# A change to a kernel

A Trainium2 kernel in raw Bass. Each change is traced through the code before it is run; then its result is given, and at the end why.

## The inputs

From the reference program:

~~~python
kernel_name = 'mk_gnn_resnorm_d2_gnn_r8_48f0ff'
~~~

The reference program's inputs, by name, type and shape:

~~~text
x: float32 [6250, 128]
src: int32 [206250]
dst: int32 [206250]
edge_attr_64: float32 [206250, 64]
L0_gnn_W_pre: float32 [320, 128]
L0_gnn_b_pre: float32 [128]
L0_gnn_W_post1: float32 [1664, 128]
L0_gnn_b_post1: float32 [128]
L0_gnn_W_post2: float32 [128, 128]
L0_gnn_b_post2: float32 [128]
L1_gnn_gcn_w: float32 [128, 128]
L1_gnn_gcn_b: float32 [128]
L1_gnn_gat_w: float32 [128, 256]
L1_gnn_att_src: float32 [2, 128]
L1_gnn_att_dst: float32 [2, 128]
L1_gnn_gat_b: float32 [128]
L1_gnn_ln_gamma: float32 [128]
L1_gnn_ln_beta: float32 [128]
~~~

## The kernel

This version passes the check below. Parts that the changes do not touch are left out, as marked.

~~~python
from contextlib import ExitStack
import concourse.bass as bass
from concourse import mybir
F32 = mybir.dt.float32
BF16 = mybir.dt.bfloat16
F16 = mybir.dt.float16
I32 = mybir.dt.int32
ALU = mybir.AluOpType
ACT = mybir.ActivationFunctionType
ds = bass.ds
N = 6250
E = 206250
# ... lines 13 to 24 stand in the diff
BIG = 1.0e30
EPS = 1e-5
WD = 6
DW = 30
# ... lines 29 to 37 left out
KW = 64 + W
GROUPS = [(g * 512, min(512, NP - g * 512)) for g in range((NP + 511) // 512)]
class Entry:
    def __init__(self, i, o):
        self.i, self.o = i, o
    def at(self, n=0):
        return self.i + (self.o + n)
    def slot(self, m):
        return self.o % m
    def uses(self, m, n=0):
        return (self.i + (self.o + m * (1 + n))) // m
    def first(self, m):
        return isinstance(self.i, int) and self.i + self.o < m
def pipeline(eng, T, U, D, stages):
    for i in range(D):
        for lag, f in stages:
            if i >= lag:
                f(Entry(i // U * U, i % U - lag))
    with eng.bass.Fori(D, T, U, engines=bass.OrderedEngineSet([eng.engine])) as i:
        for k in range(U):
            for lag, f in stages:
                f(Entry(i, k - lag))
    for k in range(D):
        for lag, f in stages:
            if k < lag:
                f(Entry(T, k - lag))
class Chain:
    def __init__(self, eng, sem):
        self.eng, self.sem, self.n = eng, sem, 0
# ... lines 67 to 69 left out
    def sync(self):
        self.eng.wait_ge(self.sem, self.n)
# ... lines 72 to 74 left out
def build(nc, d, out, upto=99):
    with ExitStack() as top:
        def sem(name):
            return top.enter_context(nc.semaphore(name))
        def sbt(stack, name, shape, dt=F32):
            return stack.enter_context(nc.sbuf_tensor(name, shape, dt))
        def pst(stack, name, shape, dt=F32):
            return stack.enter_context(nc.psum_tensor(name, shape, dt))
        def dram(name, shape, dt=F32):
            return nc.dram_tensor(name, shape, dt).ap()
        Atab = dram("Atab", [NP, 128])
        Btab = dram("Btab", [NP, 128])
        MM = dram("MM", [2, EP], BF16)
        MD = dram("MD", [NCH, 128, 12], I32)
        DF = dram("DF", [EP])
        TBI = dram("TBI", [2 * TMAX], I32)
        TBF = dram("TBF", [TMAX], F32)
        X1D = dram("X1D", [NP, 128])
        XS = dram("XS", [NP, 128])
        RPD = dram("RPD", [NP])
        VL = dram("VL", [EP + 384, 2])
        WTD = dram("WTD", [2, NR * 128])
        TAB = dram("TAB", [NP, 130])
        ADT = dram("ADT", [NP, 2])
        DQ = dram("DQ", [3, NP])
        DEG = dram("DEG", [NP])
        acc = sbt(top, "acc", [128, 5, NP])
        baseF = sbt(top, "baseF", [128, TMAX + 16])
        tb = sbt(top, "tb", [1, 2 * TMAX + 64], I32)
# ... lines 104 to 106 left out
        ones = sbt(top, "ones", [128, 128])
# ... lines 108 to 110 left out
        s_sync = sem("s_sync")
        s_pad = sem("s_pad")
        l_gw = sem("l_gw")
        with ExitStack() as ph:
# ... lines 115 to 118 left out
            dn = sbt(ph, "dn", [128, COLS], I32)
            dp = sbt(ph, "dp", [128, COLS], I32)
            mk = sbt(ph, "mk", [128, COLS], BF16)
# ... lines 122 to 136 stand in the diff
            pb = [pst(ph, f"pb{k}", [128, 512]) for k in range(2)]
            p_in = sem("p_in")
            p_idx = sem("p_idx")
            p_row = sem("p_row")
            p_c = sem("p_c")
# ... lines 142 to 156 left out
            p_fin = sem("p_fin")
            blk = ph.enter_context(nc.Block())
            @blk.sync
            def _(e):
                e.dma_start(wsd[:, 0, :], d["wpre"][0:128, :]).then_inc(p_in, 16)
                e.dma_start(wsd[:, 1, :], d["wpre"][128:256, :]).then_inc(p_in, 16)
                for k in range(2):
# ... lines 164 to 170 stand in the diff
                    for t, o in ((Atab, 0), (Btab, 128)):
                        e.dma_start(t[g * 640:(g + 1) * 640, :].rearrange("(b p) f -> p b f", p=128),
                                    stg[:, g % 2, :, o:o + 128]).then_inc(p_out[g % 2], 16)
# ... lines 174 to 176 left out
            def _(e):
                e.memset(ident[:, :], 0.0).then_inc(p_c, 1)
                e.wait_ge(p_c, 1)
                e.affine_select(out=ident[:, :], in_=ident[:, :], compare_op=ALU.not_equal, fill=1.0,
                                base=0, pattern=[[-1, 128]], channel_multiplier=1).then_inc(p_c, 1)
                e.memset(ones[:, :], 1.0).then_inc(p_c, 1)
                e.memset(onesb[:, :], 1.0).then_inc(p_c, 1)
                e.iota(iotaW[:, :], pattern=[[1, WB0]], base=0, channel_multiplier=0,
# ... lines 185 to 194 stand in the diff
                e.wait_ge(p_msk, 1)
                e.dma_start(MM[0, :].rearrange("(p t) -> p t", p=128), mk[:, :]).then_inc(p_fin, 16)
                e.dma_start(MM[1, :].rearrange("(p t) -> p t", p=128), mk2[:, :]).then_inc(p_fin, 16)
                e.dma_start(DF.rearrange("(p t) -> p t", p=128), dp[:, :].bitcast(F32)).then_inc(p_fin, 16)
                e.wait_ge(p_tab, 2)
                e.dma_start(TBI.rearrange("(k j p) -> p k j", k=2, p=128), tabi[:, :, :], allow_slow_non_contiguous=True).then_inc(p_fin, 16)
                e.dma_start(TBF.rearrange("(j p) -> p j", p=128), tabf[:, 1, :], allow_slow_non_contiguous=True).then_inc(p_fin, 16)
                e.wait_ge(p_fin, 80)
                e.dma_start(tb[0:1, 0:2 * TMAX], TBI.rearrange("(a n) -> a n", a=1)).then_inc(p_fin, 16)
                e.dma_start(baseF[:, 0:TMAX], TBF.partition_broadcast(128)).then_inc(p_fin, 16)
                e.wait_ge(p_fin, 112)
            @blk.tensor
            def _(e):
                e.wait_ge(p_in, 48)
                e.wait_ge(p_c, 3)
                for b in range(NB):
# ... lines 211 to 215 left out
                    e.matmul(t[:, 0:128], xb, wsd[:, 0, :], start=True, stop=True)
                    e.matmul(t[:, 128:256], xb, wsd[:, 1, :], start=True, stop=False)
                    e.matmul(t[:, 128:256], ones[:, :], bpre[:, :], start=False, stop=True).then_inc(p_mm, 1)
                    if b == 0:
                        e.wait_ge(p_rw, 1)
                        for k in range(2):
                            e.matmul(pb[k][:, 0:NCH], ones[0:1, :], rows[0:1, k, 0:NCH],
                                     start=True, stop=True).then_inc(p_bc, 1)
            @blk.scalar
            def _(e):
                for k in range(2):
                    e.dma_start(rowi[0:1, k, 0:NCH],
                                d["lin"][1:1 + EP].rearrange("(a c b) -> a c b", a=1, b=CH)[:, :, k * (CH - 1)],
                                allow_slow_non_contiguous=True).then_inc(p_row, 16)
                def chunks(g):
                    n = min(128, NCH - g * 128)
                    e.dma_start(mc[0:n, g % 2, :, :], d["meta"][g * 128:g * 128 + n, :, :]).then_inc(p_mc[g % 2], 16)
# ... lines 233 to 242 left out
                for g in range(4):
                    n = min(128, NCH - g * 128)
                    e.wait_ge(p_v, g + 1)
                    e.dma_start(VL[g * 128 * CH:(g * 128 + n) * CH, :].rearrange("(c x) k -> c x k", c=n),
                                vo[0:n, :, :]).then_inc(p_vo, 16)
                    e.dma_start(MD[g * 128:g * 128 + n, :, :], mc[0:n, g % 2, :, :]).then_inc(p_md, 16)
# ... lines 249 to 255 stand in the diff
                e.wait_ge(p_md, 64)
            @blk.vector
            def _(e):
                ch = Chain(e, p_d)
                R = lambda k: rows[0:1, k, 0:NCH]
                e.wait_ge(p_row, 32)
                ch(e.tensor_copy(R(1), rowi[0:1, 0, 0:NCH]))
                ch(e.tensor_copy(R(2), rowi[0:1, 1, 0:NCH]))
                ch(e.memset(R(6), 1.0))
                ch.sync()
                ch(e.tensor_tensor(rowi[0:1, 0, 0:NCH], R(2), R(1), ALU.subtract))
# ... lines 267 to 281 stand in the diff
                    ch(e.tensor_scalar(tb[0:1, TK + k:TK + k + 1], o, float(-TLESS), None, ALU.add))
# ... lines 283 to 313 stand in the diff
                ch.sync()
                e.tensor_copy(tabi[:, :, :], tabf[:, :, :]).then_inc(p_tab, 1)
                e.engine_nop().then_inc(p_tab, 1)
                e.wait_ge(p_idx, 32)
                ch(e.tensor_tensor(mk[:, :], dn[:, :], dp[:, :], ALU.is_equal))
                ch(e.tensor_tensor(mk2[:, :], dn[:, :], dp[:, :], ALU.not_equal))
                ch.sync()
                ch(e.tensor_scalar(mk2[:, :], mk2[:, :], BIG, None, ALU.mult))
                ch(e.tensor_copy(dp[:, :].bitcast(F32), dn[:, :]))
                ch.raises(p_msk)
                for g in range(4):
                    q, n = g % 2, min(128, NCH - g * 128)
# ... lines 326 to 329 left out
                    src = mc[0:n, q, :, 0:4].rearrange("c p s -> c s p")
                    dst = mc[0:n, q, :, 4:8].rearrange("c p s -> c s p")
                    part = lambda a: a.rearrange("c (s p) -> c s p", s=4)
                    ch(e.tensor_scalar(part(hl[0:n, 0, :]), src, 7, None, ALU.arith_shift_right))
                    ch(e.tensor_scalar(part(hl[0:n, 1, :]), src, 127, None, ALU.bitwise_and))
                    ch.sync()
                    ch(e.scalar_tensor_tensor(part(vo[0:n, :, 0]), dst, float(NB), part(hl[0:n, 0, :]), ALU.mult, ALU.add))
                    ch(e.tensor_copy(vo[0:n, :, 1], hl[0:n, 1, :]))
                    ch.sync()
                    eq = hl[0:n, 0, :].rearrange("c (p s) -> c p s", s=4)
                    ch(e.tensor_tensor(eq, mc[0:n, q, :, 4:8], mc[0:n, q, :, 8:12], ALU.is_equal))
                    ch.sync()
                    ch(e.scalar_tensor_tensor(mc[0:n, q, :, 8:12], eq, -65536.0, mc[0:n, q, :, 4:8],
                                              ALU.mult, ALU.add))
# ... lines 344 to 368 left out
def wait(e, s, v):
    if not isinstance(v, int) or v > 0:
        e.wait_ge(s, v)
def keep(e, regs, j, b):
    e.reg_mov(regs[j.slot(len(regs))], b)
    return b
def kept(e, regs, j):
    return e.snap(regs[j.slot(len(regs))], min_val=0, max_val=N)
def wait_sync(e, s, v, pad):
    e.wait_ge(s, v)
    e.sem_inc(pad, 1)
def load_T(e, tb, k):
# ... lines 381 to 386 stand in the diff
    sbt, pst = v["sbt"], v["pst"]
    used = []
    def sem(name):
        used.append(nc.alloc_semaphore(name=name))
        return used[-1]
    acc, baseF, tb = v["acc"], v["baseF"], v["tb"]
    ident, iotaW, nid, onesb = v["ident"], v["iotaW"], v["nid"], v["onesb"]
    Atab, Btab, MM, MD, DF = v["Atab"], v["Btab"], v["MM"], v["MD"], v["DF"]
    with ExitStack() as ph:
        ms = sbt(ph, "ms", [128, 4, 4], I32)
        md = sbt(ph, "md", [128, 4, 8], I32)
# ... lines 398 to 404 stand in the diff
        ohb = sbt(ph, "ohb", [128, 2, 4, W], BF16)
        ST = sbt(ph, "ST", [128, 2, 2, CH])
        BS = sbt(ph, "BS", [128, 2, 2, CH])
        SN = sbt(ph, "SN", [128, 128])
        Z = [pst(ph, f"Z{k}", [128, CH]) for k in range(2)]
        ET = [pst(ph, f"ET{k}", [128, CH]) for k in range(2)]
        SS = pst(ph, "SS", [128, 512])
        BK = [pst(ph, f"BK{k}", [128, CH]) for k in range(2)]
        TT = pst(ph, "TT", [128, 512])
# ... lines 414 to 424 stand in the diff
        s_p1 = sem("l_p1")
        s_d2 = sem("l_d2")
        s_r = sem("l_r")
# ... lines 428 to 432 left out
        s_d3 = sem("l_d3")
# ... lines 434 to 443 left out
        s_sync = v["s_sync"]
        blk = ph.enter_context(nc.Block())
        U, D = 4, 8
        @blk.sync
        def _(e):
            for k in range(4):
                e.dma_start(WB[0:64, k, :], d["wpre"][256:320, :]).then_inc(l_we, 16)
# ... lines 451 to 486 stand in the diff
                for s in range(4):
                    e.indirect_dma_start(G[:, k, s, :], None, Atab,
                                         bass.IndirectOffsetOnAxis(ap=ms[:, k, s:s + 1], axis=0)).then_inc(l_g[k], 16)
            pipeline(e, T, U, D, [(0, gather)])
        @blk.vector
        def _(e):
            e.memset(ST[:, :, :, :], 0.0).then_inc(s_i, 1)
            e.memset(SN[:, :], 0.0).then_inc(s_i, 1)
            e.wait_ge(s_i, 2)
# ... lines 496 to 502 stand in the diff
                                ALU.subtract, ALU.is_equal).then_inc(s_zr, 1)
            def d2(j):
                wait(e, s_p1, j.at(1))
                wait(e, l_g[j.slot(4)], 64 * j.uses(4))
                if not j.first(4):
                    wait(e, s_p2, j.at(-3))
                e.tensor_tensor(EE[:, j.slot(4), 1, :], Z[j.slot(2)][:, :],
# ... lines 510 to 516 stand in the diff
                                       baseF[:, ds(j.at(), 1)],
                                       md[:, k, :].unsqueeze(2).to_broadcast([128, 8, W]),
                                       ALU.add, ALU.is_equal).then_inc(s_oh, 1)
# ... lines 520 to 533 stand in the diff
                keep(e, regs, j, base_of(e, tb, j))
            def d4(j, S, n, lo, turn, s_out):
                b = kept(e, regs, j)
# ... lines 537 to 539 left out
                a = acc[:, lo:lo + n, ds(b, W)]
# ... lines 541 to 545 left out
            pipeline(e, T, U, D, [(4, base), (2, d2), (0, d1), (3, hot), (4, d3), (4, d4a), (6, d4b)])
        @blk.scalar
        def _(e):
            T = load_T(e, tb, 0)
            def a1(j):
# ... lines 551 to 555 left out
            def half(j):
                q = j.slot(2)
                wait(e, s_oh, j.at(1))
                if not j.first(2):
# ... lines 560 to 571 stand in the diff
                if not j.first(2):
                    wait(e, s_p4, j.at(-1))
                e.copy(BS[:, q, a, :], BK[a][:, :]).then_inc(s_a2[a], 1)
            def a2a(j):
                back(j, 0)
            def a2b(j):
                back(j, 1)
            def e1(j):
# ... lines 580 to 582 left out
                    wait(e, s_t1, j.at())
                e.copy(SN[0:2 * W, :], SS[0:2 * W, 0:128]).then_inc(s_e1, 1)
            def e2(j):
# ... lines 586 to 592 stand in the diff
            e.wait_ge(s_i, 2)
            T = load_T(e, tb, 0)
# ... lines 595 to 601 stand in the diff
                    mm = e.matmul(Z[q][:, s * 128:(s + 1) * 128], ZR[0:KW, k, s * 128:(s + 1) * 128], WB[0:KW, k, :],
                                  start=True, stop=True)
                mm.then_inc(s_p1, 1)
            def p2(j):
                q, k = j.slot(2), j.slot(4)
                wait(e, s_sq, j.at(1))
                if not j.first(2):
                    wait(e, s_d3, j.at(-1))
                for s in range(4):
                    mm = e.transpose(ET[q][:, s * 128:(s + 1) * 128], EE[:, k, 0, s * 128:(s + 1) * 128], ident[:, :])
                mm.then_inc(s_p2t, 1)
                wait(e, s_oh, j.at(1))
# ... lines 614 to 634 left out
            def t2(j):
                if j.o >= -2:
                    wait(e, s_e2, j.at(1))
                    wait(e, s_d4a, T)
                    wait(e, s_d4b, j.at())
                    e.transpose(TT[:, W:W + 128], SN[:, :], ident[:, :]).then_inc(s_t1, 1)
            def p3(j, a):
                q = j.slot(2)
                wait(e, s_d3, j.at(1))
                if not j.first(1):
                    wait(e, s_a2[a], j.at())
                for s in range(4):
                    mm = e.transpose(BK[a][:, s * 128:(s + 1) * 128], ST[:, q, a, s * 128:(s + 1) * 128], ident[:, :])
# ... lines 648 to 665 left out
def steps(n, stages, before=None):
# ... lines 667 to 680 left out
def phase_n1(nc, d, v):
    sbt, pst = v["sbt"], v["pst"]
    used = []
    def sem(name):
        used.append(nc.alloc_semaphore(name=name))
        return used[-1]
    acc, ident, ones, dinv = v["acc"], v["ident"], v["ones"], v["dinv"]
# ... lines 688 to 690 left out
    with ExitStack() as ph:
# ... lines 692 to 701 left out
        tmp = sbt(ph, "tmp1", [128, 4, 512])
# ... lines 703 to 754 left out
        def _(e):
# ... lines 756 to 762 left out
            def load(g):
# ... lines 764 to 773 left out
                e.dma_start(dq[:, g % 3, :, 0:n], DQ[:, c].partition_broadcast(128)).then_inc(n_q[g % 3], 16)
# ... lines 775 to 975 left out
def phase_sum(nc, d, v):
    sbt, pst = v["sbt"], v["pst"]
    used = []
    def sem(name):
        used.append(nc.alloc_semaphore(name=name))
        return used[-1]
    acc, ident, iotaW = v["acc"], v["ident"], v["iotaW"]
    XS, RPD, VL, WTD, tb, baseF = v["XS"], v["RPD"], v["VL"], v["WTD"], v["tb"], v["baseF"]
    s_sync, s_pool = v["s_sync"], v["s_pool"]
    with ExitStack() as ph:
# ... lines 986 to 996 left out
        jt = sbt(ph, "jt", [1, 4], I32)
        jf = sbt(ph, "jf", [1, 3])
        cf = sbt(ph, "cf", [1, TMAX])
        meta = sbt(ph, "metac", [128, 4, 12], I32)
# ... lines 1001 to 1008 left out
        before = rest[:, NB * DB:NB * DB + 4 * NR * RUN]
        R = before[:, 0:2 * NR * RUN].rearrange("p (g n) -> p g n", g=NR)
# ... lines 1011 to 1013 left out
        l_g = [v["sem"](f"c_g{k}") for k in range(4)]
        l_r = v["sem"]("c_r")
# ... lines 1016 to 1029 left out
        s_oh = sem("c_oh")
# ... lines 1031 to 1053 left out
        def _(e):
# ... lines 1055 to 1060 left out
            for k, t in enumerate(("gcnb", "gamma", "beta")):
                e.dma_start(v["gb"][:, k, :], d[t].partition_broadcast(128)).then_inc(v["l_gw"], 16)
            e.wait_ge(s_jt, 1)
            j0 = entry0(e)
            def load(x):
                k = x.slot(4)
                c = e.value_load(tb[0:1, ds(nth(e, j0, x), 1)], min_val=0, max_val=NCH - 1)
                if not x.first(4):
                    wait_sync(e, l_g[k], 64 * x.uses(4, -1), s_sync)
                    wait_sync(e, s_oh, x.at(-3), s_sync)
                e.dma_start(meta[:, k, :], d["meta"][ds(c, 1), :, :].rearrange("a p s -> (a p) s")).then_inc(l_mt[k], 16)
# ... lines 1072 to 1081 left out
        def _(e):
            e.iota(iotaD[:, :], pattern=[[1, WD * NB]], base=0, channel_multiplier=0,
                   allow_small_or_imprecise_dtypes=True).then_inc(s_io, 1)
            e.iota(iotaR[:, :], pattern=[[1, RUN]], base=0, channel_multiplier=0,
                   allow_small_or_imprecise_dtypes=True).then_inc(s_io, 1)
            e.iota(wb[:, :], pattern=[[128, NR]], base=0, channel_multiplier=1,
                   allow_small_or_imprecise_dtypes=True).then_inc(s_io, 1)
            def gather(x):
                k = x.slot(4)
                wait(e, l_mt[k], 16 * x.uses(4))
# ... lines 1092 to 1094 left out
                for s in range(4):
                    e.indirect_dma_start(G[:, k, s, :], None, XS,
                                         bass.IndirectOffsetOnAxis(ap=meta[:, k, s:s + 1], axis=0)).then_inc(l_g[k], 16)
            e.wait_ge(s_jt, 1)
            X = entries(e)
            gather(Entry(0, 0))
            gather(Entry(0, 1))
# ... lines 1102 to 1105 left out
            gather(Entry(0, 2))
            gather(Entry(0, 3))
            with e.bass.Fori(4, X, 4, engines=bass.OrderedEngineSet([e.engine])) as i:
                for o in range(4):
                    gather(Entry(i, o))
        @blk.vector
        def _(e):
# ... lines 1113 to 1116 left out
            ch(e.tensor_scalar(rr[:, :], rr[:, :], float(EP), None, ALU.min))
            ch.sync()
            ch(e.tensor_tensor(rc[0:1, 0, :], hi, lo, ALU.subtract))
            ch.sync()
            ch(e.tensor_scalar(rc[0:1, 1, :], rc[0:1, 0, :], float(RUN), FAR, ALU.is_le, ALU.mult))
            ch.sync()
            ch(e.tensor_tensor(rc[0:1, 0, :], rc[0:1, 1, :], lo, ALU.add))
            ch.sync()
            ch(e.tensor_reduce(jf[:, 0:1], rc[0:1, 0, :], mybir.AxisListType.X, ALU.min))
# ... lines 1126 to 1132 stand in the diff
            ch(e.tensor_scalar(cf[:, :], tb[0:1, 0:TMAX], float(CH), jf[:, 1:2], ALU.mult, ALU.is_lt))
            ch.sync()
            ch(e.tensor_reduce(jf[:, 2:3], cf[:, :], mybir.AxisListType.X, ALU.add))
            ch.sync()
            ch(e.tensor_scalar(jt[:, 0:1], jf[:, 2:3], float(TMAX - JN - 8), None, ALU.min))
            ch.sync()
            ch(e.tensor_tensor(jt[:, 1:2], tb[0:1, TK:TK + 1], jt[:, 0:1], ALU.subtract))
            ch.sync()
            ch(e.tensor_scalar(jt[:, 1:2], jt[:, 1:2], TLESS - JN + 3, None, ALU.add))
            ch.sync()
            ch(e.tensor_scalar(jt[:, 1:2], jt[:, 1:2], 2, 2, ALU.arith_shift_right, ALU.arith_shift_left))
            ch.sync()
            ch(e.tensor_scalar(jt[:, 1:2], jt[:, 1:2], 4, None, ALU.max))
            ch.raises(s_jt)
            ch(e.tensor_scalar(wt[0:1, 1, 0:NW], lo, -1.0, jf[:, 1:2], ALU.mult, ALU.add))
            ch(e.tensor_copy(wt[0:1, 0, 0:NW], lo))
            ch.sync()
            ch(e.tensor_scalar(wt[0:1, 1, 0:NW], wt[0:1, 1, 0:NW], 0.0, float(RUN), ALU.max, ALU.min))
# ... lines 1151 to 1155 left out
            ch(e.tensor_scalar(wb[:, :], wb[:, :], float(WD * NB), None, ALU.mult))
            for g in range(NR):
                ch(e.tensor_scalar(mr[:, g, :], iotaR[:, :], wc[:, 1, g:g + 1], -FAR, ALU.is_ge, ALU.mult))
            ch.sync()
            j0, X = entry0(e), entries(e)
            e.sem_inc(s_ot, 2)
            def pair(k, t, w):
                e.tensor_scalar(O1[:, k, t, :], iotaD[:, 0:128], VA[:, 1, t, ds(w, 1)], None, ALU.is_equal)
                return e.tensor_scalar(O2[:, k, t, :], iotaD[:, :], VA[:, 0, t, ds(w, 1)], None, ALU.is_equal)
            def total(at, k, n, added):
                wait(e, s_ap, n)
                wait(e, s_ad, added)
                a = acc[:, 1, ds(at, DB)]
                e.tensor_tensor(a, a, OT[k][:, 0:DB], ALU.add).then_inc(s_ot, 1)
            def onehot(x):
                k = x.slot(4)
                wait(e, l_mt[k], 16 * x.uses(4))
                if not x.first(4):
                    wait(e, s_mm, x.at(-3))
                e.scalar_tensor_tensor(oh[:, k, :, :], iotaW[:, 0:W].unsqueeze(1).to_broadcast([128, 4, W]),
                                       baseF[:, ds(nth(e, j0, x), 1)],
                                       meta[:, k, 4:8].unsqueeze(2).to_broadcast([128, 4, W]),
                                       ALU.add, ALU.is_equal).then_inc(s_oh, 1)
# ... lines 1179 to 1233 left out
        def _(e):
            e.sem_inc(s_ap, 2)
            e.wait_ge(s_jt, 1)
            X = entries(e)
# ... lines 1238 to 1243 left out
            def gathered(x):
                k, q = x.slot(4), x.slot(2)
                wait(e, s_oh, x.at(1))
                wait(e, l_g[k], 64 * x.uses(4))
# ... lines 1248 to 1290 left out
def phase_gcn(nc, d, v):
    sem, sbt, pst = v["sem"], v["sbt"], v["pst"]
    acc, ident, ones, dinv = v["acc"], v["ident"], v["ones"], v["dinv"]
    TAB, ADT = v["TAB"], v["ADT"]
    NG = len(GROUPS)
    with ExitStack() as ph:
        gw, gwT, at, gb, w = v["gw"], v["gwT"], v["at"], v["gb"], v["l_gw"]
# ... lines 1298 to 1306 left out
        Q = [pst(ph, f"Q{k}", [128, 512]) for k in range(2)]
# ... lines 1308 to 1471 left out
def phase_gat(nc, d, v):
    sem, sbt, pst = v["sem"], v["sbt"], v["pst"]
    acc, baseF, tb, iotaW = v["acc"], v["baseF"], v["tb"], v["iotaW"]
    ident, ones, TAB, ADT = v["ident"], v["ones"], v["TAB"], v["ADT"]
    with ExitStack() as ph:
        meta = sbt(ph, "metat", [128, 8, 12], I32)
# ... lines 1478 to 1502 left out
        l_g = [sem(f"g_g{k}") for k in range(8)]
# ... lines 1504 to 1528 left out
        s_sync = v["s_sync"]
        blk = ph.enter_context(nc.Block())
        U, D = 8, 8
        @blk.sync
        def _(e):
            T = load_T(e, tb, 1)
            def load(j):
# ... lines 1536 to 1538 left out
                if not j.first(8):
                    wait_sync(e, l_g[k], before[0], s_sync)
                    for s in (s_nq, s_a1, s_lt0):
                        wait_sync(e, s, before[1], s_sync)
                e.dma_start(meta[:, k, :], d["meta"][ds(c, 1), :, :].rearrange("a p s -> (a p) s")).then_inc(l_mt[k], 16)
                e.dma_start(ad[:, k, :], ADT[ds(b, W), :].rearrange("(a n) h -> a (n h)", a=1).to_broadcast([2, 2 * W])).then_inc(l_mt[k], 16)
            pipeline(e, T, U, D, [(0, load)])
        @blk.gpsimd
        def _(e):
            T = load_T(e, tb, 1)
            def gather(j):
                k = j.slot(8)
                wait(e, l_mt[k], 32 * j.uses(8))
# ... lines 1552 to 1554 left out
                for s in range(4):
                    e.indirect_dma_start(G[:, k, s, :], None, TAB,
                                         bass.IndirectOffsetOnAxis(ap=meta[:, k, s:s + 1], axis=0)).then_inc(l_g[k], 16)
            pipeline(e, T, U, D, [(0, gather)])
        @blk.vector
        def _(e):
# ... lines 1561 to 1564 left out
            T = load_T(e, tb, 1)
            base = {}
            regs = [e.alloc_register(f"g_base{k}") for k in range(8)]
# ... lines 1568 to 1570 left out
            def window(j):
# ... lines 1572 to 1574 left out
                e.tensor_scalar(iob[:, q, :], iotaW[:, 0:W], baseF[:, ds(j.at(), 1)], None, ALU.add).then_inc(s_iob, 1)
            def outside(j):
                k, q = j.slot(8), j.slot(2)
                wait(e, l_mt[k], 32 * j.uses(8))
# ... lines 1579 to 1584 left out
            def masked(j):
                k, q = j.slot(8), j.slot(2)
                wait(e, l_g[k], 64 * j.uses(8))
# ... lines 1588 to 1595 left out
            def highest(j):
                q = j.slot(2)
                wait(e, s_t1, j.at(1))
                e.tensor_reduce(lt[:, q, 0:1], MT[q][:, 0:256], mybir.AxisListType.X, ALU.max).then_inc(s_mx, 1)
            def score(j):
                k, q = j.slot(8), j.slot(2)
                wait(e, l_mt[k], 32 * j.uses(8))
                wait(e, s_mx, j.at(1))
                e.tensor_tensor(lt[:, q, 1:2], lt[:, q, 0:1], ad[:, k, :], ALU.add).then_inc(s_lt0, 1)
            def leak_score(j):
# ... lines 1606 to 1609 left out
                e.scalar_tensor_tensor(lt[:, q, 2:3], lt[:, q, 1:2], 0.2, lt[:, q, 1:2], ALU.mult, ALU.max).then_inc(s_lt, 1)
# ... lines 1611 to 1624 left out
            def step_max(j):
# ... lines 1626 to 1629 left out
                e.tensor_tensor(df[:, q, :].rearrange("p (n h) -> p h n", h=2), L(base[0]),
                                ln[:, q, 0, :].rearrange("p (n h) -> p h n", h=2), ALU.subtract).then_inc(s_df, 1)
            def leak(j):
                q = j.slot(2)
                wait(e, s_a1, j.at(1))
                e.scalar_tensor_tensor(TE[:, q, :], TE[:, q, :], 0.2, TE[:, q, :], ALU.mult, ALU.max).then_inc(s_lk, 1)
# ... lines 1636 to 1651 left out
        def _(e):
            T = load_T(e, tb, 1)
            def a1(j):
                k, q = j.slot(8), j.slot(2)
                wait(e, s_mx, j.at(1))
                wait(e, l_mt[k], 32 * j.uses(8))
# ... lines 1658 to 1665 left out
            def keep_max(j):
                b = base_of(e, tb, j)
                wait(e, s_df, j.at(1))
                e.copy(acc[0:1, 3:5, ds(b, W)], ln[:, j.slot(2), 0, :].rearrange("p (n h) -> p h n", h=2)).then_inc(s_st, 1)
# ... lines 1670 to 1689 left out
        def _(e):
            e.wait_ge(s_i, 4)
            T = load_T(e, tb, 1)
# ... lines 1693 to 1740 left out
def phase_n3(nc, d, v, out):
    sem, sbt, pst = v["sem"], v["sbt"], v["pst"]
    acc, ident, X1D = v["acc"], v["ident"], v["X1D"]
    NG, NB, R = len(GROUPS), NP // 128, 3
    with ExitStack() as ph:
# ... lines 1746 to 1787 left out
        def _(e):
# ... lines 1789 to 1791 left out
            for k, t in enumerate(("gatb", "gamma", "beta")):
                e.dma_start(gb[:, k, :], d[t].partition_broadcast(128)).then_inc(w, 16)
# ... lines 1794 to 1931 left out
def lay_out(x, src, dst, edge_attr_64, np):
    pad = EP - E
    src = np.concatenate([np.asarray(src), np.zeros(pad, np.int32)])
# ... lines 1935 to 1978 left out
~~~

## The check

Each version is built for the chip and then run in the instruction-level simulator with its race detector on. The run must end, and the outputs must be finite and agree with the reference within bounds. A version can fail by a data race, a semaphore race, a deadlock, NaN or inf, wrong values, a read of memory that it has not written, or a refusal by the build. The simulator fills memory that was never written with NaN and refuses most reads of bytes that still belong to an earlier tile.

## Change 1, to the kernel above

~~~diff
--- before.py
+++ after.py
@@ -13,12 +13,13 @@
 NP = 6400
 NB = NP // 128
 CH = 512
-NCH = (E + CH - 1) // CH
+NPR = (E + 2 * CH - 1) // (2 * CH)
+NCH = 2 * NPR
 EP = NCH * CH
 COLS = EP // 128
 W = 32
 WB0 = 64
-TMAX = 640
+TMAX = 896
 TJ = TMAX // 128
 TK = 2 * TMAX + 24
 TLESS = 64
@@ -122,15 +123,17 @@
             mk2 = sbt(ph, "mk2", [128, COLS], BF16)
             rows = sbt(ph, "rows", [1, 7, NCH + 1])
             rowi = sbt(ph, "rowi", [1, 2, NCH + 1], I32)
-            ob = sbt(ph, "ob", [128, 2, NCH])
-            iotaC = sbt(ph, "iotaC", [128, NCH])
+            ob = sbt(ph, "ob", [128, 2, NPR])
+            iotaC = sbt(ph, "iotaC", [128, NPR])
             tcol = sbt(ph, "tcol", [128, TJ])
             mc = sbt(ph, "mc", [128, 2, 128, 12], I32)
             hl = sbt(ph, "hl", [128, 2, CH], I32)
             vo = sbt(ph, "vo", [128, CH, 2])
             vp = sbt(ph, "vp", [128, 6])
-            tmp = sbt(ph, "tmp", [128, 2, NCH])
-            cols = sbt(ph, "cols", [128, 6])
+            pf = vo[:, 0:NCH, 0]
+            tmp = sbt(ph, "tmp", [128, 2, NPR])
+            cols = sbt(ph, "cols", [128, 7])
+            odd = sbt(ph, "odd", [128, 1], I32)
             tabf = sbt(ph, "tabf", [128, 2, TJ])
             tabi = sbt(ph, "tabi", [128, 2, TJ], I32)
             pw = [pst(ph, f"pw{k}", [128, 512]) for k in range(4)]
@@ -164,7 +167,7 @@
                     c = slice(k * NP // 2, (k + 1) * NP // 2)
                     e.dma_start(xT[:, c], d["xT"][:, c]).then_inc(p_x[k], 16)
                     if k == 0:
-                        e.wait_ge(p_c, 9)
+                        e.wait_ge(p_c, 10)
                         e.dma_start(bpre[0:1, :], d["bpre"].rearrange("(a n) -> a n", a=1)).then_inc(p_in, 16)
                 for g in range(NB // 5):
                     e.wait_ge(p_ev, 5 * (g + 1))
@@ -185,10 +188,11 @@
                        allow_small_or_imprecise_dtypes=True).then_inc(p_c, 1)
                 e.iota(cols[:, 5:6], pattern=[[0, 1]], base=0, channel_multiplier=1,
                        allow_small_or_imprecise_dtypes=True).then_inc(p_c, 1)
-                e.iota(iotaC[:, :], pattern=[[1, NCH]], base=0, channel_multiplier=0,
+                e.iota(iotaC[:, :], pattern=[[1, NPR]], base=0, channel_multiplier=0,
                        allow_small_or_imprecise_dtypes=True).then_inc(p_c, 1)
                 e.iota(tcol[:, :], pattern=[[128, TJ]], base=0, channel_multiplier=1,
                        allow_small_or_imprecise_dtypes=True).then_inc(p_c, 1)
+                e.iota(odd[:, :], pattern=[[0, 1]], base=0, channel_multiplier=1).then_inc(p_c, 1)
                 e.memset(bpre[:, :], 0.0).then_inc(p_c, 1)
                 e.memset(vp[:, :], -1.0).then_inc(p_c, 1)
                 e.memset(acc[:, 1:5, :], 0.0).then_inc(p_z, 1)
@@ -249,7 +253,7 @@
                     if g < 2:
                         e.wait_ge(p_md, 16 * (g + 1))
                         chunks(g + 2)
-                e.wait_ge(p_c, 10)
+                e.wait_ge(p_c, 11)
                 e.dma_start(VL[EP:EP + 384, :].rearrange("(p k) x -> p (k x)", k=3), vp[:, :]).then_inc(p_vp, 16)
                 e.wait_ge(p_vp, 16)
                 e.wait_ge(p_vo, 64)
@@ -267,15 +271,18 @@
                 ch.sync()
                 ch(e.tensor_scalar(rowi[0:1, 1, 0:NCH], rowi[0:1, 0, 0:NCH], 5, None, ALU.arith_shift_right))
                 ch.sync()
-                ch(e.tensor_scalar(R(4), rowi[0:1, 1, 0:NCH], 1.0, None, ALU.add))
-                ch.sync()
-                ch(e.tensor_tensor_scan(R(5), R(6), R(4), 0.0, ALU.mult, ALU.add))
-                ch.sync()
-                ch(e.tensor_tensor(R(0), R(5), R(4), ALU.subtract))
+                Q = lambda k: rows[0:1, k, 0:NPR]
+                ch(e.tensor_tensor(Q(3), rowi[0:1, 1, 0:NCH:2], rowi[0:1, 1, 1:NCH:2], ALU.max))
+                ch.sync()
+                ch(e.tensor_scalar(Q(4), Q(3), 2.0, 2.0, ALU.mult, ALU.add))
+                ch.sync()
+                ch(e.tensor_tensor_scan(Q(5), Q(6), Q(4), 0.0, ALU.mult, ALU.add))
+                ch.sync()
+                ch(e.tensor_tensor(Q(0), Q(5), Q(4), ALU.subtract))
                 ch.sync()
                 for k, m in ((0, 2), (1, 3)):
                     o = rowi[0:1, 0, k:k + 1]
-                    ch(e.tensor_scalar(o, rows[0:1, 5, NCH - 1:NCH], float(2 ** m - 1), None, ALU.add))
+                    ch(e.tensor_scalar(o, rows[0:1, 5, NPR - 1:NPR], float(2 ** m - 1), None, ALU.add))
                     ch.sync()
                     ch(e.tensor_scalar(o, o, m, m, ALU.arith_shift_right, ALU.arith_shift_left))
                     ch.sync()
@@ -283,31 +290,41 @@
                 ch.sync()
                 e.engine_nop().then_inc(p_rw, 1)
                 e.wait_ge(p_bc, 2)
-                e.wait_ge(p_c, 8)
+                e.wait_ge(p_c, 9)
                 ch(e.tensor_scalar(cols[:, 4:5], cols[:, 5:6], float(WB0), float(-WB0), ALU.is_ge, ALU.mult))
                 ch.sync()
                 ch(e.tensor_tensor(nid[:, :], cols[:, 5:6], cols[:, 4:5], ALU.add))
-                ch(e.tensor_copy(ob[:, 0, :], pb[0][:, 0:NCH]))
-                ch(e.tensor_copy(ob[:, 1, :], pb[1][:, 0:NCH]))
+                ch(e.tensor_copy(ob[:, 0, 0:NPR], pb[0][:, 0:NPR]))
+                ch(e.tensor_copy(pf[:, :], pb[1][:, 0:NCH]))
+                ch(e.tensor_scalar(odd[:, :], odd[:, :], 1, None, ALU.bitwise_and))
+                ch.sync()
+                ch(e.tensor_copy(cols[:, 6:7], odd[:, :]))
+                ch(e.tensor_tensor(tmp[:, 0, 0:NPR], pf[:, 1:NCH:2], pf[:, 0:NCH:2], ALU.subtract))
+                ch.sync()
+                ch(e.tensor_scalar(tmp[:, 0, 0:NPR], tmp[:, 0, 0:NPR], float(-W // 2), None, ALU.add))
+                ch.sync()
+                ch(e.scalar_tensor_tensor(ob[:, 1, 0:NPR], tmp[:, 0, 0:NPR], cols[:, 6:7], pf[:, 0:NCH:2],
+                                          ALU.mult, ALU.add))
                 ch.sync()
                 for j in range(TJ):
                     t = tcol[:, j:j + 1]
-                    ch(e.tensor_scalar(tmp[:, 0, :], ob[:, 0, :], t, None, ALU.is_le))
+                    ch(e.tensor_scalar(tmp[:, 0, 0:NPR], ob[:, 0, 0:NPR], t, None, ALU.is_le))
                     ch.sync()
-                    ch(e.tensor_reduce(cols[:, 0:1], tmp[:, 0, :], mybir.AxisListType.X, ALU.add))
+                    ch(e.tensor_reduce(cols[:, 0:1], tmp[:, 0, 0:NPR], mybir.AxisListType.X, ALU.add))
                     ch.sync()
                     ch(e.tensor_scalar(tabf[:, 0, j:j + 1], cols[:, 0:1], -1.0, None, ALU.add))
                     ch.sync()
-                    ch(e.tensor_scalar(tmp[:, 0, :], iotaC[:, :], tabf[:, 0, j:j + 1], None, ALU.is_equal))
+                    ch(e.tensor_scalar(tmp[:, 0, 0:NPR], iotaC[:, 0:NPR], tabf[:, 0, j:j + 1], None, ALU.is_equal))
                     ch.sync()
                     for k in range(2):
-                        ch(e.tensor_tensor(tmp[:, 1, :], tmp[:, 0, :], ob[:, k, :], ALU.mult))
+                        ch(e.tensor_tensor(tmp[:, 1, 0:NPR], tmp[:, 0, 0:NPR], ob[:, k, 0:NPR], ALU.mult))
                         ch.sync()
-                        ch(e.tensor_reduce(cols[:, 1 + k:2 + k], tmp[:, 1, :], mybir.AxisListType.X, ALU.add))
+                        ch(e.tensor_reduce(cols[:, 1 + k:2 + k], tmp[:, 1, 0:NPR], mybir.AxisListType.X, ALU.add))
                         ch.sync()
                     ch(e.tensor_tensor(cols[:, 3:4], t, cols[:, 1:2], ALU.subtract))
                     ch.sync()
-                    ch(e.tensor_scalar(cols[:, 4:5], cols[:, 3:4], float(W), cols[:, 2:3], ALU.mult, ALU.add))
+                    ch(e.tensor_scalar(cols[:, 4:5], cols[:, 3:4], float(W // 2), cols[:, 2:3], ALU.mult, ALU.add))
+                    ch(e.tensor_scalar(tabf[:, 0, j:j + 1], tabf[:, 0, j:j + 1], 2.0, cols[:, 6:7], ALU.mult, ALU.add))
                     ch.sync()
                     ch(e.tensor_scalar(tabf[:, 1, j:j + 1], cols[:, 4:5], float(N), None, ALU.min))
                     ch.sync()
@@ -381,6 +398,11 @@
     return e.value_load(tb[0:1, TK + k:TK + k + 1], min_val=NCH - TLESS, max_val=TMAX - TLESS) + TLESS
 def chunk_of(e, tb, j):
     return e.value_load(tb[0:1, ds(j.at(), 1)], min_val=0, max_val=NCH - 1)
+def pair_of(e, tb, j):
+    return e.value_load(tb[0:1, ds(j.at(), 1)], min_val=0, max_val=NCH - 2)
+def wait_pair(e, s, j, n):
+    if j.o % 2 == 0:
+        e.wait_ge(s[j.slot(4) // 2], n * j.uses(4))
 def base_of(e, tb, j):
     return e.value_load(tb[0:1, ds(j.at() + TMAX, 1)], min_val=0, max_val=N)
 def phase_l0(nc, d, v):
@@ -398,7 +420,7 @@
         ZR = sbt(ph, "ZR", [128, 4, CH])
         WB = sbt(ph, "WB", [128, 4, 128])
         dstb = sbt(ph, "dstb", [128, 4, CH])
-        mm2 = sbt(ph, "mm2", [128, 4, 2, CH], BF16)
+        mm2 = sbt(ph, "mm2", [128, 2, 2, 2 * CH], BF16)
         G = sbt(ph, "G", [128, 4, 4, 128])
         EE = sbt(ph, "EE", [128, 4, 2, CH])
         oh = sbt(ph, "oh", [128, 4, 8, W])
@@ -414,11 +436,11 @@
         S1v = TT[:, 0:3 * W].rearrange("p (a n) -> p a n", a=3)
         S2v = TT[:, 3 * W:5 * W].rearrange("p (a n) -> p a n", a=2)
         l_we = sem("l_we")
-        l_ms = [sem(f"l_ms{k}") for k in range(4)]
-        l_md = [sem(f"l_md{k}") for k in range(4)]
-        l_in = [sem(f"l_in{k}") for k in range(4)]
-        l_db = [sem(f"l_db{k}") for k in range(4)]
-        l_m = [sem(f"l_m{k}") for k in range(4)]
+        l_ms = [sem(f"l_ms{k}") for k in range(2)]
+        l_md = [sem(f"l_md{k}") for k in range(2)]
+        l_in = [sem(f"l_in{k}") for k in range(2)]
+        l_db = [sem(f"l_db{k}") for k in range(2)]
+        l_m = [sem(f"l_m{k}") for k in range(2)]
         l_g = [v["sem"](f"l_g{k}") for k in range(4)]
         s_zr = sem("l_zr")
         s_oh = sem("l_oh")
@@ -451,36 +473,42 @@
             T = load_T(e, tb, 0)
             regs = [e.alloc_register(f"l_chunk{k}") for k in range(4)]
             def loads(j):
-                c, b = keep(e, regs, j, chunk_of(e, tb, j)), base_of(e, tb, j)
-                k = j.slot(4)
-                e0 = c * CH
-                src = (d["meta"][ds(c, 1), :, 0:4].rearrange("a p s -> (a p) s"), d["eft"][:, ds(e0, CH)],
-                       Btab[ds(b, W), :], DF[ds(e0, CH)].partition_broadcast(W))
-                gathered, done = 64 * j.uses(4, -1), j.at(-3)
+                if j.o % 2:
+                    return
+                o = Entry(j.i, j.o + 1)
+                c = keep(e, regs, j, pair_of(e, tb, j))
+                bases = base_of(e, tb, j), base_of(e, tb, o)
+                k, e0, done = j.slot(4), c * CH, j.at(-2)
+                r = k // 2
+                two = slice(k, k + 2)
                 if not j.first(4):
-                    wait_sync(e, l_g[k], gathered, s_sync)
-                e.dma_start(ms[:, k, :], src[0]).then_inc(l_ms[k], 16)
+                    wait_sync(e, l_g[k], 64 * j.uses(4, -1), s_sync)
+                    wait_sync(e, l_g[k + 1], 64 * j.uses(4, -1), s_sync)
+                e.dma_start(ms[:, two, :], d["meta"][ds(c, 2), :, 0:4].rearrange("a p s -> p a s")).then_inc(l_ms[r], 16)
                 if not j.first(4):
                     wait_sync(e, s_p1, done, s_sync)
-                e.dma_start(ZR[0:64, k, :], src[1]).then_inc(l_in[k], 16)
-                e.dma_start(WB[64:KW, k, :], src[2]).then_inc(l_in[k], 16)
+                e.dma_start(ZR[0:64, two, :].rearrange("p a n -> p (a n)"), d["eft"][:, ds(e0, 2 * CH)]).then_inc(l_in[r], 16)
+                for h in range(2):
+                    e.dma_start(WB[64:KW, k + h, :], Btab[ds(bases[h], W), :]).then_inc(l_in[r], 16)
                 if not j.first(4):
                     wait_sync(e, s_zr, done, s_sync)
-                e.dma_start(dstb[64:KW, k, :], src[3]).then_inc(l_db[k], 16)
+                e.dma_start(dstb[64:KW, two, :].rearrange("p a n -> p (a n)"),
+                            DF[ds(e0, 2 * CH)].partition_broadcast(W)).then_inc(l_db[r], 16)
             def load_dst(j):
+                if j.o % 2:
+                    return
                 k = j.slot(4)
-                c = e.snap(regs[k], min_val=0, max_val=NCH - 1)
-                src = MD[ds(c, 1), :, 4:12].rearrange("a p s -> (a p) s")
+                c = e.snap(regs[k], min_val=0, max_val=NCH - 2)
                 if not j.first(4):
-                    wait_sync(e, s_oh, j.at(-3), s_sync)
-                e.dma_start(md[:, k, :], src).then_inc(l_md[k], 16)
+                    wait_sync(e, s_oh, j.at(-2), s_sync)
+                e.dma_start(md[:, k:k + 2, :], MD[ds(c, 2), :, 4:12].rearrange("a p s -> p a s")).then_inc(l_md[k // 2], 16)
             pipeline(e, T, U, D, [(0, loads), (2, load_dst)])
         @blk.gpsimd
         def _(e):
             T = load_T(e, tb, 0)
             def gather(j):
                 k = j.slot(4)
-                wait(e, l_ms[k], 16 * j.uses(4))
+                wait_pair(e, l_ms, j, 16)
                 if not j.first(4):
                     wait(e, s_d2, j.at(-3))
                 e.sem_inc(s_pool, 1)
@@ -496,7 +524,7 @@
             T = load_T(e, tb, 0)
             def d1(j):
                 k = j.slot(4)
-                wait(e, l_db[k], 16 * j.uses(4))
+                wait_pair(e, l_db, j, 16)
                 if not j.first(4):
                     wait(e, s_p1, j.at(-3))
                 e.tensor_scalar(ZR[64:KW, k, :], dstb[64:KW, k, :], baseF[64:KW, ds(j.at(), 1)], nid[64:KW, 0:1],
@@ -510,7 +538,7 @@
                                 G[:, j.slot(4), :, :].rearrange("p s f -> p (s f)"), ALU.add).then_inc(s_d2, 1)
             def hot(j):
                 k = j.slot(4)
-                wait(e, l_md[k], 16 * j.uses(4))
+                wait_pair(e, l_md, j, 16)
                 if not j.first(4):
                     wait(e, s_p4, j.at(-3))
                 e.scalar_tensor_tensor(oh[:, k, :, :], iotaW[:, 0:W].unsqueeze(1).to_broadcast([128, 8, W]),
@@ -520,14 +548,14 @@
             def d3(j):
                 k, q = j.slot(4), j.slot(2)
                 wait(e, s_p2t, j.at(1))
-                wait(e, l_m[k], 16 * j.uses(4))
+                wait_pair(e, l_m, j, 16)
                 if not j.first(2):
                     wait(e, s_p3[1], j.at(-1))
                 if not j.first(1):
                     wait(e, s_d3, j.at())
-                e.tensor_tensor_scan(ST[:, q, 0, :], mm2[:, k, 0, :], ET[q][:, :], ST[:, 1 - q, 0, CH - 1:CH],
+                e.tensor_tensor_scan(ST[:, q, 0, :], mm2[:, k // 2, 0, ds(k % 2 * CH, CH)], ET[q][:, :], ST[:, 1 - q, 0, CH - 1:CH],
                                      ALU.mult, ALU.max)
-                e.tensor_tensor_scan(ST[:, q, 1, :], mm2[:, k, 1, :], ET[q][:, :], ST[:, 1 - q, 1, CH - 1:CH],
+                e.tensor_tensor_scan(ST[:, q, 1, :], mm2[:, k // 2, 1, ds(k % 2 * CH, CH)], ET[q][:, :], ST[:, 1 - q, 1, CH - 1:CH],
                                      ALU.max, ALU.min).then_inc(s_d3, 1)
             regs = [e.alloc_register(f"l_base{k}") for k in range(4)]
             def base(j):
@@ -560,12 +588,14 @@
                     wait(e, s_t1, j.at(-1))
                 e.copy(ohb[:, q, :, :], oh[:, j.slot(4), 0:4, :]).then_inc(s_a1, 1)
             def masks(j):
-                c = chunk_of(e, tb, j)
-                k = j.slot(4)
+                if j.o % 2:
+                    return
+                c = pair_of(e, tb, j)
+                r = j.slot(4) // 2
                 if not j.first(4):
-                    wait(e, s_d3, j.at(-3))
+                    wait(e, s_d3, j.at(-2))
                     e.sem_inc(s_pad, 1)
-                e.dma_start(mm2[:, k, :, :], MM[:, ds(c * CH, CH)].partition_broadcast(128)).then_inc(l_m[k], 16)
+                e.dma_start(mm2[:, r, :, :], MM[:, ds(c * CH, 2 * CH)].partition_broadcast(128)).then_inc(l_m[r], 16)
             def back(j, a):
                 q = j.slot(2)
                 wait(e, s_p3[a], j.at(1))
@@ -586,7 +616,7 @@
                 wait(e, s_p4, j.at(1))
                 wait(e, s_t1, j.at(2))
                 e.copy(SN[2 * W:4 * W, :], SS[2 * W:4 * W, 0:128]).then_inc(s_e2, 1)
-            pipeline(e, T, U, D, [(4, e1), (1, masks), (2, a1), (6, e2), (5, a2a), (5, a2b), (3, half)])
+            pipeline(e, T, U, D, [(4, e1), (2, a1), (2, masks), (6, e2), (5, a2a), (5, a2b), (3, half)])
         @blk.tensor
         def _(e):
             e.wait_ge(l_we, 64)
@@ -595,7 +625,7 @@
             def p1(j):
                 q, k = j.slot(2), j.slot(4)
                 wait(e, s_zr, j.at(1))
-                wait(e, l_in[k], 32 * j.uses(4))
+                wait_pair(e, l_in, j, 48)
                 if not j.first(2):
                     wait(e, s_d2, j.at(-1))
                 for s in range(4):
@@ -1126,7 +1156,7 @@
             ch.sync()
             ch(e.tensor_tensor(jt[:, 2:3], jf[:, 0:1], rr[0:1, NW:NW + 1], ALU.min))
             ch.sync()
-            ch(e.tensor_scalar(jt[:, 3:4], jt[:, 2:3], 9, 9, ALU.arith_shift_right, ALU.arith_shift_left))
+            ch(e.tensor_scalar(jt[:, 3:4], jt[:, 2:3], 10, 10, ALU.arith_shift_right, ALU.arith_shift_left))
             ch.sync()
             ch(e.tensor_copy(jf[:, 1:2], jt[:, 3:4]))
             ch.sync()
~~~

### Trace

1. Hunks, in order.
- Constants: NPR and NCH become pair-based. TMAX goes 640→896, which moves TJ, TK, `baseF`, `tb` and `cf`.
- First-phase buffers: `ob`, `iotaC` and `tmp` become NPR wide, `pf` is a view of `vo`, `cols` gets 7 columns and `odd` is new.
- `p_c` waits: 9→10, 10→11 and 8→9, with one more iota.
- Vector prologue: pair maxima, scan over NPR, odd/even base selection, table with parity.
- Helpers `pair_of` and `wait_pair`.
- l0: `mm2` reshaped; `l_ms`, `l_md`, `l_in`, `l_db`, `l_m` shrink to two semaphores each.
- Loads, gathers, masks, d1, hot, d3 and p1 use pairs; `masks` moves to lag 2.
- phase_sum: shift 9→10.

2. Constants. E = 206250, and 206250/1024 = 201.4, so NPR = 202, NCH = 404 (was 403), EP = 206848, COLS = 1616. `pb[k][:, 0:NCH]` holds 404 fp32, under the 512 of a bank. TK = 1816 and `tb` has 1856 columns, so `TK + 1` fits. TJ = 7.

3. `p_c` counts. The Pool order is ident memset, affine_select, ones, onesb, iotaW, cols, iotaC, tcol, odd, bpre, vp. That gives odd = 9, bpre = 10, vp = 11. The waits 9 (vector), 10 (sync) and 11 (scalar) match these positions.

4. Table arithmetic. `Q(4)` = 2·max + 2, so every pair offset is even. For even t the base is (t−off)·16 + B0. For odd t it is (t−off)·16 + B0 + (B1−B0−16) = (t−off−1)·16 + B1. Parity of t is parity of the partition, since `tcol` steps 128. The chunk is 2·pair + odd. Total for all-zero spans: 404, rounded to 404 and 408. The values are consistent.

5. Does `pf` in `vo` clash with the later write of `vo`? The pf reads are vector instructions followed by `ch.sync()`, and `part(vo[...])` is written by the same engine long after. No DMA touches `vo` before `p_v`. Closed.

6. Who writes all of `rows[0:1, 0, 0:NCH]` before TensorE reads it? TensorE still issues `e.matmul(pb[k][:, 0:NCH], ones[0:1, :], rows[0:1, k, 0:NCH]`, with k = 0 and 1. Row 1 is filled by `R(1)`. Row 0 is now written only by `ch(e.tensor_tensor(Q(0), Q(5), Q(4), ALU.subtract))`, columns 0..201. The hunks cover that stretch whole, and no other line writes `R(0)`. Columns 202..403 are therefore never written and hold NaN. The vector copy takes only `pb[0][:, 0:NPR]`, so the outputs stay clean, yet the matmul does read unwritten memory. This is a run-time fault.

7. l0 pair semaphores. For j = 0, slot 0, r = 0: `l_in[0]` receives 16 for ZR plus 2×16 for WB = 48, and `wait_pair(e, l_in, j, 48)` wants 48·1. For j = 2, slot 2, `l_in[1]` reaches 48. For j = 4, uses = 2, so 96 is wanted. Odd entries skip the wait, but the even entry before them on the same engine has waited for the pair. The reload at j = 4 waits `s_p1 >= j.at(-2)` = 2, meaning entries 0 and 1 are done, and both `l_g[0]` and `l_g[1]` at 64. Counts close.

8. `masks` at lag 2. Loading entry 4 waits `s_d3 >= 2`; d3 runs at lag 4 on VectorE and needs `l_m` of its own pair, entries 0 and 1, loaded earlier. `e.snap(regs[k])` in `load_dst` uses even slots, which `keep` wrote two stages earlier. After `loads` at j = 2 only slot 2 is rewritten, so slot 0 survives. No cycle appears.

9. Interleaving A0, B0, A1, B1 changes the scan carry `ST[:, 1 - q, 0, CH - 1:CH]` when a chunk spans 32 nodes or more. At 33 edges per node 512 edges span about 16 nodes if destinations are evenly spread, so this would rarely matter. The drawn data are not printed; left as a secondary question.

10. phase_sum: rounding down to 1024 aligns with pairs, so all entries with chunk below the boundary precede the rest. That fits the count in `cf`.

11. Space. The top-level growth is (912−656)·4 = 1024 bytes for `baseF` and (1856−1344)·4 = 2048 for `tb`. A `[1, n]` tensor reserves its bytes on all partitions. Does l0 still fit? Per partition:
- `acc` 5·6400·4 = 128000; `baseF` 3648; `tb` 7424; `ones` 512. Sum 139584.
- `ms` 64, `md` 128, `ZR` 8192, `WB` 2048, `dstb` 8192, `mm2` 2·2·1024·2 = 8192, `G` 8192, `EE` 16384, `oh` 4096, `ohb` 512, `ST` 8192, `BS` 8192, `SN` 512. Sum 72896.

Together 212480. `ident` is used as a 128×128 operand of fp32 transposes; its declaration is left out, but at fp32 it takes 512, giving 212992. The Trainium skill's SBUF page gives 224 KiB active less 16 KiB of descriptor scratch, about 208 KiB = 212992. The sum is already at that figure before `iotaW` (64 elements, at least 128 bytes), `nid` and `onesb`, all live in l0.

12. Cross-check against the passing version: 3072 bytes less gives 209920 plus those small tensors, under 212992. So the same count fits before and goes over after. `mm2` keeps its size, and nothing allocated in l0 shrinks. The NPR-wide buffers that shrank belong to the first phase and give l0 nothing back.

13. Weighing. The space overflow is met at build time and does not depend on scheduling; its uncertainty is the exact limit and the unseen declarations. If the build accepted it, the unwritten half of `rows` row 0 would be read by the broadcast matmul. Pair semaphores, table values and slot reuse close. The forecast is a build refusal for lack of SBUF when l0 allocates its buffers, with the unwritten read behind it.

Verdict before the run: the build refuses it (chance of passing: 14 in 100).

### Result

The version was refused by the build.

~~~text
AssertionError: ran out of SBUF while allocating tensor BS (dt.float32[128, 2, 2, 512]); need 8192B, have 7776B (base=221568, top=229344)
  line 1999, in make: build(nc, d, out, upto)
  line 369, in build: phase_l0(nc, d, locals())
  line 429, in phase_l0: BS = sbt(ph, "BS", [128, 2, 2, CH])
  line 81, in sbt: return stack.enter_context(nc.sbuf_tensor(name, shape, dt))
~~~

## Trying a fix

Step 11 found it. `BS` needs 8192 and has 7776; `SN` follows with 512, so 928 bytes are missing. `TMAX = 896` added 3072; 768 returns 1536 and keeps `TJ` whole. Step 6's unwritten columns of `rows` row 0 are mended too.

~~~diff
--- before.py
+++ after.py
@@ -20,5 +20,5 @@
 W = 32
 WB0 = 64
-TMAX = 896
+TMAX = 768
 TJ = TMAX // 128
 TK = 2 * TMAX + 24
@@ -224,5 +224,5 @@
                         e.wait_ge(p_rw, 1)
                         for k in range(2):
-                            e.matmul(pb[k][:, 0:NCH], ones[0:1, :], rows[0:1, k, 0:NCH],
+                            e.matmul(pb[k][:, 0:(NPR, NCH)[k]], ones[0:1, :], rows[0:1, k, 0:(NPR, NCH)[k]],
                                      start=True, stop=True).then_inc(p_bc, 1)
             @blk.scalar
~~~

Saving 512 bytes in `baseF` and 1024 in `tb` leaves 608 after `SN`. The broadcast reads 202 written columns of row 0 and 404 of row 1. With no chunk spanning 32 nodes the tables need 408 entries; 768 leaves 360 for wider ones, fewer than 896 did. Later phases, whose allocations are partly unseen, still carry 1536 extra bytes, and `cf` adds 512. Those and the new pair DMAs, unrun so far, are the main risks. Chance of passing: 66 in 100.

The patched version passed the check.

The run confirms that every phase fits with `TMAX = 768` and that the check accepts the narrower broadcast; it was not run on a chip. The patch cures the shortage. It gives up table room: if spans add up to 195 extra windows, all in the wider chunk of a pair, 404 + 2 · 195 = 794 entries exceed 768. Neither hunk was tested alone, so the need for the `rows` hunk is not proven.

## Why change 1 failed

The deciding rule is the allocator's limit, given by the message: a tensor of the outer stack stays reserved through `phase_l0`, and a `[1, n]` tensor takes its bytes on all partitions. With `TMAX = 640` the phase ended at 227200, 2144 below the top, and that spare room protected it. The new `mm2` keeps its 8192 bytes, so the pair loads did not cause the shortage.

On a chip. The build refuses this version, so no program exists and nothing reaches a chip.

The trace in hindsight. Steps 11 and 12 decided it. The printed tensors before `BS` sum to 203776, and the message's base is 17792 above that, likely the 16384 bytes of descriptor scratch plus 1408 bytes of tensors, `ident`, `iotaW`, `nid` and `onesb` among them. Step 11 rested on left-out declarations for these, and on a page's limit; the message settles whether the phase fits.

Step 6 named a second fault: `rows[0:1, 0, 0:NCH]` is read while `Q(0)` fills only `NPR` columns. It was not run, because the build stopped first. The patched version lacks it, through `(NPR, NCH)[k]`. The patched version keeps the interleaving of step 9, which passes on the checked inputs; for other data it stays open.

To carry over. When a constant that sizes tensors of the outer stack grows, add the extra bytes to the fullest later phase, counting a `[1, n]` tensor on every partition, and compare the sum with the allocator's limit.
